# A change to a kernel

A Trainium2 kernel in raw Bass. Each change is traced through the code before it is run; then its result is given, and at the end why.

## The inputs

From the reference program:

~~~python
kernel_name = 'mk_adaln_ffn_d1_seqx_r4_86e2f0'
_drawn_inputs = setup_inputs
def setup_inputs(seed: int=0):
    np.random.seed(seed)
    _w = jnp.asarray
    def _rec_inputs():
        import jax
        import jax.numpy as jnp
        _rk = jax.random.key(seed)
        x = -7.109e-05 + 0.9999 * jax.random.normal(jax.random.fold_in(_rk, 1), (8, 256, 1024), jnp.float32)
        _lenS = 256 - jax.random.randint(jax.random.fold_in(_rk, 7), (8,), 0, max(1, 256 // 4) + 1, jnp.int32)
        _lenS2 = 256 - jax.random.randint(jax.random.fold_in(_rk, 8), (8,), 0, max(1, 256 // 4) + 1, jnp.int32)
        itok_B_0_15 = jax.random.randint(jax.random.fold_in(_rk, 11), (8,), 0, 16, jnp.int32)
        return (x, itok_B_0_15)
    x, itok_B_0_15 = _rec_inputs()
    def _L0_cond_setup():
        import jax, jax.numpy as jnp
        import numpy as np
        MAX_LORAS = 16
        IN, OUT = (1024, 1024)
        B, S = (8, 512)
        key = jax.random.key(seed)
        k1, k2, k3 = jax.random.split(key, 3)
        x = jax.random.normal(k1, (B, S, IN), dtype=jnp.float32)
        adapter_ids = jax.random.randint(k2, (B,), 0, MAX_LORAS)
        weight = jax.random.normal(k3, (MAX_LORAS, OUT, IN), dtype=jnp.float32) * 0.02
        return {'x': x, 'adapter_ids': adapter_ids, 'weight': weight}
    _L0_cond_all = _L0_cond_setup()
    _L0_cond_in = {k: v for k, v in _L0_cond_all.items() if k in ('weight',)}
    del _L0_cond_all
    def _L0_ffn_setup():
        import jax, jax.numpy as jnp
        import numpy as np
        B, L, H, Dh, M = (4, 512, 16, 64, 256)
        D = H * Dh
        key = jax.random.key(seed)
        kx, ku, kd, kp = jax.random.split(key, 4)
        x = jax.random.normal(kx, (B, L, D), dtype=jnp.float32)
        up = jax.random.normal(ku, (H, Dh, M), dtype=jnp.float32)
        down = jax.random.normal(kd, (H, M, Dh), dtype=jnp.float32)
        perm = jax.random.permutation(kp, D)
        return {'x': x, 'up': up, 'down': down, 'perm': perm}
    _L0_ffn_all = _L0_ffn_setup()
    _L0_ffn_in = {k: v for k, v in _L0_ffn_all.items() if k in ('up', 'down', 'perm')}
    del _L0_ffn_all
    return {'x': x, 'itok_B_0_15': itok_B_0_15, 'L0_cond_weight': _L0_cond_in['weight'], 'L0_ffn_up': _L0_ffn_in['up'], 'L0_ffn_down': _L0_ffn_in['down'], 'L0_ffn_perm': _L0_ffn_in['perm']}
def setup_inputs(seed=0):
    import zlib
    import numpy as np
    out = dict(_drawn_inputs(seed))
    spreads = {}
    factors = {}
    for name, (base, spread) in spreads.items():
        noise = np.random.default_rng([zlib.crc32(name.encode()), seed]).standard_normal(out[name].shape)
        drawn = base * np.exp(spread * noise) if base else spread * noise
        out[name] = jnp.asarray(drawn.astype(out[name].dtype))
    for name, factor in factors.items():
        out[name] = (out[name] * factor).astype(out[name].dtype)
    return out
~~~

## The kernel

This version passes the check below.

~~~python
from contextlib import ExitStack
import numpy as np
import concourse.bass as bass
from concourse import mybir
F32 = mybir.dt.float32
F32R = mybir.dt.float32r
I32 = mybir.dt.int32
ALU = mybir.AluOpType
ACT = mybir.ActivationFunctionType
P = 128
B, S, D = 8, 256, 1024
NW = 16
H, DH, M = 16, 64, 256
KT = D // P
OU = 256
OT = OU // P
LPB = D // OU
BC = 2
CH = B // BC
TOK = BC * S
LU = BC * LPB
FU = H // 2
MT = M // P
HALF = KT // 2
NL = B * LPB
NF = CH * FU
FIRST = [(0, 1), (1, 3), (3, 5), (5, KT)]
PIECES = len(FIRST)
X_BY_ACT = 2
WARM = 4
WRAW, WS, XS = 4, 2, 2
YS, TG, SS, HS, XR = 4, 6, 2, 2, 10
SKEW = 11
STEPS = NF + SKEW
UP_STEPS = (7, 8)
UP_HEADS = FU // len(UP_STEPS)
UP_AFTER, DOWN_AFTER = 5, 6
ROWS_AHEAD, LAG = 3, 5
def build(nc, x_cols, x_rows, w, up, down, perm, ids, out_rows):
    y_rows = nc.dram_tensor("y_rows", [CH * D, TOK], F32, kind="Internal").ap()
    ctx = ExitStack()
    with ctx:
        def sb(name, shape, dt):
            return ctx.enter_context(nc.sbuf_tensor(name, shape, dt))
        def pb(name, shape):
            return ctx.enter_context(nc.psum_tensor(name, shape, F32))
        def sem(name):
            return ctx.enter_context(nc.semaphore(name))
        ones = sb("ones", [P, TOK], F32)
        idx = sb("idx", [P, CH, FU], I32)
        w_raw = sb("w_raw", [P, WRAW, KT, OU], F32)
        w_hi = sb("w_hi", [P, WS, KT, OU], F32R)
        w_lo = sb("w_lo", [P, WS, KT, OU], F32R)
        x_raw = sb("x_raw", [P, KT, S], F32)
        x_hi = sb("x_hi", [P, XS, KT, S], F32R)
        x_lo = sb("x_lo", [P, XS, KT, S], F32R)
        up_hi = sb("up_hi", [P, FU, M], F32R)
        up_lo = sb("up_lo", [P, FU, M], F32R)
        down_sb = sb("down_sb", [P, H, MT, DH], F32)
        y_out = sb("y_out", [P, YS, OT, S], F32)
        t_raw = sb("t_raw", [P, TG, TOK], F32)
        t_hi = sb("t_hi", [P, SS, TOK], F32R)
        t_lo = sb("t_lo", [P, SS, TOK], F32R)
        hidden = sb("hidden", [P, HS, MT, 2, TOK], F32)
        rows = sb("rows", [P, XR, TOK], F32)
        up_raw = hidden[:, 0, :, :, :].rearrange("p m h t -> p (m h t)").rearrange("p (f m) -> p f m", f=FU)
        ps_y = [pb(f"ps_y{i}", [P, OT, S]) for i in range(2)]
        ps_up = [pb(f"ps_up{m}", [P, 2, TOK]) for m in range(MT)]
        ps_dn = [pb(f"ps_dn{i}", [P, TOK]) for i in range(2)]
        perm_in = sem("perm_in")
        first_w_in = [sem(f"first_w_in{n}") for n in range(PIECES)]
        first_x_in = [sem(f"first_x_in{n}") for n in range(PIECES)]
        second_w_in = [sem(f"second_w_in{n}") for n in range(2)]
        w_in = [sem(f"w_in{i}") for i in range(WRAW)]
        x_in = sem("x_in")
        up_in = sem("up_in")
        down_in = sem("down_in")
        y_parked = [sem(f"y_parked{i}") for i in range(YS)]
        t_in = [sem(f"t_in{i}") for i in range(TG)]
        rows_in = [sem(f"rows_in{i}") for i in range(XR)]
        out_written = [sem(f"out_written{i}") for i in range(XR)]
        ones_set = sem("ones_set")
        first_w_hi = sem("first_w_hi")
        first_w_lo = sem("first_w_lo")
        first_x_hi = sem("first_x_hi")
        first_x_lo = sem("first_x_lo")
        idx_ready = sem("idx_ready")
        w_hi_done = sem("w_hi_done")
        w_lo_done = sem("w_lo_done")
        x_hi_done = sem("x_hi_done")
        x_lo_done = sem("x_lo_done")
        up_hi_done = sem("up_hi_done")
        up_lo_done = sem("up_lo_done")
        lora_done = sem("lora_done")
        y_copied = sem("y_copied")
        t_hi_done = sem("t_hi_done")
        t_lo_done = sem("t_lo_done")
        up_done = sem("up_done")
        gelu_done = sem("gelu_done")
        down_done = sem("down_done")
        added = sem("added")
        block = ctx.enter_context(nc.Block(no_gpsimd_drain=True))
        def lora_of(n):
            return n if n < NL else None
        def ffn_of(n):
            return n - SKEW if n >= SKEW else None
        def w_landed(g):
            return 16 * (g // WRAW + (g % WRAW > 1))
        @block.sync
        def _(sp):
            def adapter_of(b):
                return sp.value_load(ids[0:1, b:b + 1], min_val=0, max_val=NW - 1)
            def w_rows(adapter, i, k):
                return w[bass.ds(adapter * LPB + i, 1), :, k, :].rearrange("a p k o -> (a p) k o")
            def load_w(g, adapter):
                if g == WRAW:
                    sp.wait_ge(first_w_lo, PIECES)
                elif g > WRAW:
                    sp.wait_ge(w_lo_done, 2 * (g - WRAW))
                sp.dma_start(w_raw[:, g % WRAW, :, :], w_rows(adapter, g % LPB, slice(0, KT))).then_inc(w_in[g % WRAW], 16)
            def load_x(b):
                if b == 1:
                    sp.wait_ge(first_x_lo, PIECES)
                else:
                    sp.wait_ge(x_lo_done, b - 1)
                sp.dma_start(x_raw[:, :, :], x_cols[b, :, :, :]).then_inc(x_in, 16)
            adapter = adapter_of(0)
            for n in range(PIECES):
                k = slice(*FIRST[n])
                sp.dma_start(w_raw[:, 0, k, :], w_rows(adapter, 0, k)).then_inc(first_w_in[n], 16)
                if n + 1 >= X_BY_ACT and n + 1 < PIECES:
                    k = slice(*FIRST[n + 1])
                    sp.dma_start(x_raw[:, k, :], x_cols[0, :, k, :]).then_inc(first_x_in[n + 1], 16)
            for n in range(2):
                k = slice(n * HALF, (n + 1) * HALF)
                sp.dma_start(w_raw[:, 1, k, :], w_rows(adapter, 1, k)).then_inc(second_w_in[n], 16)
            for g in range(2, NL):
                if g % LPB == 0:
                    adapter = adapter_of(g // LPB)
                load_w(g, adapter)
                if g % LPB == 3 and g // LPB + 1 < B:
                    load_x(g // LPB + 1)
                if g == UP_AFTER:
                    sp.dma_start(up_raw[:, :, :], up).then_inc(up_in, 16)
                if g == DOWN_AFTER:
                    sp.dma_start(down_sb[:, :, :, :], down).then_inc(down_in, 16)
        @block.gpsimd
        def _(pool):
            pool.dma_start(idx[:, 0, :], perm).then_inc(perm_in, 16)
            pool.wait_ge(perm_in, 16)
            for chunk in range(1, CH):
                nc.gpsimd.tensor_scalar(idx[:, chunk, :], idx[:, 0, :], D * chunk, None, ALU.add).then_inc(idx_ready, 1)
            pool.wait_ge(idx_ready, CH - 1)
            def rows_of(f):
                return bass.IndirectOffsetOnAxis(ap=idx[:, f // FU, f % FU:f % FU + 1], axis=0)
            def gather_t(f):
                chunk = f // FU
                if f % FU == 0:
                    for s in range(YS):
                        pool.wait_ge(y_parked[s], 16 * (LU // YS) * (chunk + 1))
                if f >= TG:
                    pool.wait_ge(t_lo_done, f - TG + 1)
                nc.gpsimd.indirect_dma_start(t_raw[:, f % TG, :], None, y_rows[0:D * (chunk + 1), :],
                                             rows_of(f)).then_inc(t_in[f % TG], 16)
            def gather_rows(f):
                if f >= XR:
                    pool.wait_ge(out_written[f % XR], 16 * (f // XR))
                nc.gpsimd.indirect_dma_start(rows[:, f % XR, :], None, x_rows, rows_of(f)).then_inc(rows_in[f % XR], 16)
            def scatter(f):
                pool.wait_ge(added, f + 1)
                nc.gpsimd.indirect_dma_start(out_rows, rows_of(f), rows[:, f % XR, :], None).then_inc(out_written[f % XR], 16)
            pool.wait_ge(lora_done, LU - 2)
            for f in range(ROWS_AHEAD):
                gather_rows(f)
            for f in range(NF):
                gather_t(f)
                if f + ROWS_AHEAD < NF:
                    gather_rows(f + ROWS_AHEAD)
                if f >= LAG:
                    scatter(f - LAG)
            for f in range(NF - LAG, NF):
                scatter(f)
            for s in range(XR):
                pool.wait_ge(out_written[s], 16 * ((NF - 1 - s) // XR + 1))
        @block.scalar
        def _(act):
            def w_high(g):
                if g == 1:
                    act.wait_ge(second_w_in[0], 16)
                else:
                    act.wait_ge(w_in[g % WRAW], w_landed(g))
                if g >= WS:
                    act.wait_ge(lora_done, g - WS + 1)
                for n in range(2):
                    k = slice(n * HALF, (n + 1) * HALF)
                    if g == 1 and n == 1:
                        act.wait_ge(second_w_in[1], 16)
                    nc.scalar.activation(w_hi[:, g % WS, k, :], w_raw[:, g % WRAW, k, :], ACT.Copy).then_inc(w_hi_done, 1)
            def x_high(b):
                act.wait_ge(x_in, 16 * b)
                if b >= XS:
                    act.wait_ge(lora_done, LPB * (b - XS + 1))
                nc.scalar.activation(x_hi[:, b % XS, :, :], x_raw[:, :, :], ACT.Copy).then_inc(x_hi_done, 1)
            def up_high(n):
                f = slice(n * UP_HEADS, (n + 1) * UP_HEADS)
                act.wait_ge(up_in, 16)
                nc.scalar.activation(up_hi[:, f, :], up_raw[:, f, :], ACT.Copy).then_inc(up_hi_done, 1)
            def y_copy(g):
                act.wait_ge(lora_done, g + 1)
                if g >= YS:
                    act.wait_ge(y_parked[g % YS], 16 * (g // YS))
                if g == 0:
                    nc.scalar.activation(y_out[:, 0, 0, :], ps_y[0][:, 0, :], ACT.Copy)
                    nc.scalar.activation(y_out[:, 0, 1, :], ps_dn[0][:, 0:S], ACT.Copy).then_inc(y_copied, 1)
                else:
                    nc.scalar.activation(y_out[:, g % YS, :, :], ps_y[g % 2][:, :, :], ACT.Copy).then_inc(y_copied, 1)
            def y_park(g):
                row = (g // LU) * D + (g % LPB) * OU
                tok = (g // LPB % BC) * S
                act.wait_ge(y_copied, g + 1)
                act.dma_start(y_rows[row:row + OU, tok:tok + S].rearrange("(o p) s -> p o s", o=OT),
                              y_out[:, g % YS, :, :]).then_inc(y_parked[g % YS], 16)
            def t_high(f):
                act.wait_ge(t_in[f % TG], 16 * (f // TG + 1))
                if f >= SS:
                    act.wait_ge(up_done, MT * (f - SS + 1))
                nc.scalar.activation(t_hi[:, f % SS, :], t_raw[:, f % TG, :], ACT.Copy).then_inc(t_hi_done, 1)
            def gelu(f):
                if f == 0:
                    act.wait_ge(up_lo_done, len(UP_STEPS))
                if f >= HS:
                    act.wait_ge(down_done, f - HS + 1)
                for m in range(MT):
                    act.wait_ge(up_done, MT * f + m + 1)
                    nc.scalar.activation(hidden[:, f % HS, m, :, :], ps_up[m][:, :, :], ACT.Gelu).then_inc(gelu_done, 1)
            for n in range(X_BY_ACT):
                k = slice(*FIRST[n])
                act.dma_start(x_raw[:, k, :], x_cols[0, :, k, :]).then_inc(first_x_in[n], 16)
            def first_x_high(n):
                k = slice(*FIRST[n])
                act.wait_ge(first_x_in[n], 16)
                nc.scalar.activation(x_hi[:, 0, k, :], x_raw[:, k, :], ACT.Copy).then_inc(first_x_hi, 1)
            def first_w_high(n):
                k = slice(*FIRST[n])
                act.wait_ge(first_w_in[n], 16)
                nc.scalar.activation(w_hi[:, 0, k, :], w_raw[:, 0, k, :], ACT.Copy).then_inc(first_w_hi, 1)
            for n in range(X_BY_ACT):
                first_x_high(n)
            first_w_high(0)
            for n in range(1, PIECES):
                if n >= X_BY_ACT:
                    first_x_high(n)
                first_w_high(n)
            for n in range(STEPS):
                g, f = lora_of(n), ffn_of(n)
                if g is not None:
                    if g + 1 < NL:
                        w_high(g + 1)
                    if g % LPB == 1 and g // LPB + 1 < B:
                        x_high(g // LPB + 1)
                    if g in UP_STEPS:
                        up_high(UP_STEPS.index(g))
                if n + 1 == SKEW:
                    t_high(0)
                elif f is not None and f + 1 < NF:
                    t_high(f + 1)
                if g is not None:
                    y_copy(g)
                    y_park(g)
                if f is not None:
                    gelu(f)
        @block.vector
        def _(dve):
            def w_low(g):
                for n in range(2):
                    k = slice(n * HALF, (n + 1) * HALF)
                    dve.wait_ge(w_hi_done, 2 * (g - 1) + n + 1)
                    nc.vector.tensor_tensor(w_lo[:, g % WS, k, :], w_raw[:, g % WRAW, k, :],
                                            w_hi[:, g % WS, k, :].bitcast(F32), ALU.subtract).then_inc(w_lo_done, 1)
            def x_low(b):
                dve.wait_ge(x_hi_done, b)
                nc.vector.tensor_tensor(x_lo[:, b % XS, :, :], x_raw[:, :, :], x_hi[:, b % XS, :, :].bitcast(F32),
                                        ALU.subtract).then_inc(x_lo_done, 1)
            def up_low(n):
                f = slice(n * UP_HEADS, (n + 1) * UP_HEADS)
                dve.wait_ge(up_hi_done, n + 1)
                nc.vector.tensor_tensor(up_lo[:, f, :], up_raw[:, f, :], up_hi[:, f, :].bitcast(F32),
                                        ALU.subtract).then_inc(up_lo_done, 1)
            def t_low(f):
                dve.wait_ge(t_hi_done, f + 1)
                nc.vector.tensor_tensor(t_lo[:, f % SS, :], t_raw[:, f % TG, :], t_hi[:, f % SS, :].bitcast(F32),
                                        ALU.subtract).then_inc(t_lo_done, 1)
            def add_x(f):
                dve.wait_ge(rows_in[f % XR], 16 * (f // XR + 1))
                dve.wait_ge(down_done, f + 1)
                nc.vector.tensor_tensor(rows[:, f % XR, :], ps_dn[f % 2][:, :], rows[:, f % XR, :], ALU.add).then_inc(added, 1)
            def first_x_low(n):
                k = slice(*FIRST[n])
                dve.wait_ge(first_x_hi, n + 1)
                nc.vector.tensor_tensor(x_lo[:, 0, k, :], x_raw[:, k, :], x_hi[:, 0, k, :].bitcast(F32),
                                        ALU.subtract).then_inc(first_x_lo, 1)
            def first_w_low(n):
                k = slice(*FIRST[n])
                dve.wait_ge(first_w_hi, n + 1)
                nc.vector.tensor_tensor(w_lo[:, 0, k, :], w_raw[:, 0, k, :], w_hi[:, 0, k, :].bitcast(F32),
                                        ALU.subtract).then_inc(first_w_lo, 1)
            nc.vector.memset(ones[:, :], 1.0).then_inc(ones_set, 1)
            for n in range(X_BY_ACT):
                first_x_low(n)
            first_w_low(0)
            for n in range(1, PIECES):
                if n >= X_BY_ACT:
                    first_x_low(n)
                first_w_low(n)
            for n in range(STEPS):
                g, f = lora_of(n), ffn_of(n)
                if f is not None and f > 1:
                    add_x(f - 2)
                if g is not None:
                    if g + 1 < NL:
                        w_low(g + 1)
                    if g % LPB == 1 and g // LPB + 1 < B:
                        x_low(g // LPB + 1)
                    if g in UP_STEPS:
                        up_low(UP_STEPS.index(g))
                if n + 1 == SKEW:
                    t_low(0)
                elif f is not None and f + 1 < NF:
                    t_low(f + 1)
            add_x(NF - 2)
            add_x(NF - 1)
        @block.tensor
        def _(pe):
            def warm():
                pe.wait_ge(ones_set, 1)
                for n in range(WARM):
                    nc.tensor.matmul(ps_up[0][:, 0, :], ones[:, 0:P], ones[:, :], start=True, stop=True)
            def first_lora_unit():
                accs = (ps_y[0][:, 0, :], ps_dn[0][:, 0:S])
                for n in range(PIECES):
                    ks = range(*FIRST[n])
                    pe.wait_ge(first_x_hi, n + 1)
                    pe.wait_ge(first_w_hi, n + 1)
                    for o, acc in enumerate(accs):
                        col = slice(o * P, (o + 1) * P)
                        for k in ks:
                            nc.tensor.matmul(acc, w_hi[:, 0, k, col], x_hi[:, 0, k, :], start=(k == 0), stop=False)
                    pe.wait_ge(first_x_lo, n + 1)
                    pe.wait_ge(first_w_lo, n + 1)
                    for o, acc in enumerate(accs):
                        col = slice(o * P, (o + 1) * P)
                        for k in ks:
                            nc.tensor.matmul(acc, w_hi[:, 0, k, col], x_lo[:, 0, k, :], start=False, stop=False)
                            last = nc.tensor.matmul(acc, w_lo[:, 0, k, col], x_hi[:, 0, k, :], start=False, stop=(k == KT - 1))
                last.then_inc(lora_done, 1)
            def lora_unit(g):
                b, ws = g // LPB, g % WS
                xs = b % XS
                if g % LPB == 0:
                    pe.wait_ge(x_lo_done, b)
                if g >= 2:
                    pe.wait_ge(y_copied, g - 1)
                for o in range(OT):
                    col = slice(o * P, (o + 1) * P)
                    acc = ps_y[g % 2][:, o, :]
                    for k in range(KT):
                        if o == 0 and k % HALF == 0:
                            pe.wait_ge(w_lo_done, 2 * (g - 1) + k // HALF + 1)
                        nc.tensor.matmul(acc, w_hi[:, ws, k, col], x_hi[:, xs, k, :], start=(k == 0), stop=False)
                        nc.tensor.matmul(acc, w_hi[:, ws, k, col], x_lo[:, xs, k, :], start=False, stop=False)
                        last = nc.tensor.matmul(acc, w_lo[:, ws, k, col], x_hi[:, xs, k, :], start=False, stop=(k == KT - 1))
                last.then_inc(lora_done, 1)
            def up_unit(f):
                if f == 0:
                    pe.wait_ge(up_lo_done, len(UP_STEPS))
                pe.wait_ge(t_lo_done, f + 1)
                ts = f % SS
                for m in range(MT):
                    col = slice(m * P, (m + 1) * P)
                    if f > 0:
                        pe.wait_ge(gelu_done, MT * (f - 1) + m + 1)
                    for h in range(2):
                        own = slice(h * DH, (h + 1) * DH)
                        nc.tensor.matmul(ps_up[m][:, h, :], up_hi[own, f % FU, col], t_hi[own, ts, :], start=True, stop=False)
                    for h in range(2):
                        own = slice(h * DH, (h + 1) * DH)
                        nc.tensor.matmul(ps_up[m][:, h, :], up_hi[own, f % FU, col], t_lo[own, ts, :], start=False, stop=False)
                    for h in range(2):
                        own = slice(h * DH, (h + 1) * DH)
                        last = nc.tensor.matmul(ps_up[m][:, h, :], up_lo[own, f % FU, col], t_hi[own, ts, :], start=False, stop=True)
                    last.then_inc(up_done, 1)
            def down_unit(f):
                if f == 0:
                    pe.wait_ge(down_in, 16)
                if f > 1:
                    pe.wait_ge(added, f - 1)
                for m in range(MT):
                    pe.wait_ge(gelu_done, MT * f + m + 1)
                    for h in range(2):
                        last = nc.tensor.matmul(ps_dn[f % 2][h * DH:(h + 1) * DH, :], down_sb[:, 2 * (f % FU) + h, m, :],
                                                hidden[:, f % HS, m, h, :], start=(m == 0), stop=(m == MT - 1))
                last.then_inc(down_done, 1)
            warm()
            for n in range(STEPS):
                g, f = lora_of(n), ffn_of(n)
                if g == 0:
                    first_lora_unit()
                elif g is not None:
                    lora_unit(g)
                if f is not None:
                    up_unit(f)
                    if f > 0:
                        down_unit(f - 1)
            down_unit(NF - 1)
def kernel(x, itok_B_0_15, L0_cond_weight, L0_ffn_up, L0_ffn_down, L0_ffn_perm):
    import concourse.bacc as bacc
    from concourse.bass_utils import run_bass_kernel_spmd
    x, w = np.asarray(x), np.asarray(L0_cond_weight)
    up, down = np.asarray(L0_ffn_up), np.asarray(L0_ffn_down)
    perm, ids = np.asarray(L0_ffn_perm), np.asarray(itok_B_0_15)
    arrays = {
        "x_cols": x.reshape(B, S, KT, P).transpose(0, 3, 2, 1),
        "x_rows": x.reshape(CH, BC, S, D).transpose(0, 3, 1, 2).reshape(CH * D, TOK),
        "w": w.reshape(NW * LPB, OU, KT, P).transpose(0, 3, 2, 1),
        "up": up.reshape(FU, 2, DH, M).transpose(1, 2, 0, 3).reshape(P, FU, M),
        "down": down.reshape(H, MT, P, DH).transpose(2, 0, 1, 3),
        "perm": perm.reshape(FU, P).T,
        "ids": ids.reshape(1, B),
    }
    arrays = {n: np.ascontiguousarray(a) for n, a in arrays.items()}
    nc = bacc.Bacc("TRN2", target_bir_lowering=False, num_devices=1)
    aps = [nc.dram_tensor(n, a.shape, mybir.dt.from_np(a.dtype), kind="ExternalInput").ap() for n, a in arrays.items()]
    out = nc.dram_tensor("out_rows", [CH * D, TOK], F32, kind="ExternalOutput").ap()
    build(nc, *aps, out)
    got = run_bass_kernel_spmd(nc, [arrays], core_ids=[0]).results[0]["out_rows"]
    return got.reshape(CH, D, BC, S).transpose(0, 2, 3, 1).reshape(B, S, D)
~~~

## The check

Each version is built for the chip and then run in the instruction-level simulator with its race detector on. The run must end, and the outputs must be finite and agree with the reference within bounds. A version can fail by a data race, a semaphore race, a deadlock, NaN or inf, wrong values, a read of memory that it has not written, or a refusal by the build. The simulator fills memory that was never written with NaN and refuses most reads of bytes that still belong to an earlier tile.

## Change 1, to the kernel above

~~~diff
--- before.py
+++ after.py
@@ -29,13 +29,14 @@
 X_BY_ACT = 2
 WARM = 4
 WRAW, WS, XS = 4, 2, 2
-YS, TG, SS, HS, XR = 4, 6, 2, 2, 10
-SKEW = 11
-STEPS = NF + SKEW
-UP_STEPS = (7, 8)
-UP_HEADS = FU // len(UP_STEPS)
-UP_AFTER, DOWN_AFTER = 5, 6
-ROWS_AHEAD, LAG = 3, 5
+YS, TG, SS, HS, XR = 4, 6, 2, 4, 8
+PAIR, LEAD = 2, 6
+L_GROUPS = NL // PAIR
+PAIRS = NF // PAIR
+GROUPS = PAIRS + LEAD + 1
+UP_GROUPS = (4, 5)
+UP_HEADS = FU // len(UP_GROUPS)
+UP_AFTER, DOWN_AFTER = 7, 9
 def build(nc, x_cols, x_rows, w, up, down, perm, ids, out_rows):
     y_rows = nc.dram_tensor("y_rows", [CH * D, TOK], F32, kind="Internal").ap()
     ctx = ExitStack()
@@ -46,7 +47,6 @@
             return ctx.enter_context(nc.psum_tensor(name, shape, F32))
         def sem(name):
             return ctx.enter_context(nc.semaphore(name))
-        ones = sb("ones", [P, TOK], F32)
         idx = sb("idx", [P, CH, FU], I32)
         w_raw = sb("w_raw", [P, WRAW, KT, OU], F32)
         w_hi = sb("w_hi", [P, WS, KT, OU], F32R)
@@ -63,10 +63,9 @@
         t_lo = sb("t_lo", [P, SS, TOK], F32R)
         hidden = sb("hidden", [P, HS, MT, 2, TOK], F32)
         rows = sb("rows", [P, XR, TOK], F32)
+        ones = rows[:, 0, :]
         up_raw = hidden[:, 0, :, :, :].rearrange("p m h t -> p (m h t)").rearrange("p (f m) -> p f m", f=FU)
-        ps_y = [pb(f"ps_y{i}", [P, OT, S]) for i in range(2)]
-        ps_up = [pb(f"ps_up{m}", [P, 2, TOK]) for m in range(MT)]
-        ps_dn = [pb(f"ps_dn{i}", [P, TOK]) for i in range(2)]
+        ps = [pb(f"ps{i}", [P, 2, TOK]) for i in range(4)]
         perm_in = sem("perm_in")
         first_w_in = [sem(f"first_w_in{n}") for n in range(PIECES)]
         first_x_in = [sem(f"first_x_in{n}") for n in range(PIECES)]
@@ -100,10 +99,26 @@
         down_done = sem("down_done")
         added = sem("added")
         block = ctx.enter_context(nc.Block(no_gpsimd_drain=True))
-        def lora_of(n):
-            return n if n < NL else None
-        def ffn_of(n):
-            return n - SKEW if n >= SKEW else None
+        def lora_of(j):
+            return range(PAIR * j, PAIR * (j + 1)) if j < L_GROUPS else range(0)
+        def up_of(j):
+            return range(PAIR * (j - LEAD), PAIR * (j - LEAD + 1)) if 0 <= j - LEAD < PAIRS else range(0)
+        def down_of(j):
+            return range(PAIR * (j - LEAD - 1), PAIR * (j - LEAD)) if 0 <= j - LEAD - 1 < PAIRS else range(0)
+        def up_banks(f, m):
+            j = f // PAIR + LEAD
+            return ps[2 * ((j + f) % 2) + m]
+        def down_bank(f):
+            j = f // PAIR + LEAD + 1
+            return ps[2 * (j % 2)][:, f % 2, :]
+        def y_bank(g, o):
+            if g == 0 and o == 1:
+                return ps[0][:, 0, 0:S]
+            return ps[2 * ((g // PAIR + 1) % 2) + 1][:, g % 2, o * S:(o + 1) * S]
+        def y_banks(g):
+            return ps[2 * ((g // PAIR + 1) % 2) + 1][:, g % 2, :].rearrange("p (o s) -> p o s", o=OT)
+        def split_ahead(j):
+            return L_GROUPS - 1 <= j and j + 1 - LEAD < PAIRS
         def w_landed(g):
             return 16 * (g // WRAW + (g % WRAW > 1))
         @block.sync
@@ -169,17 +184,16 @@
             def scatter(f):
                 pool.wait_ge(added, f + 1)
                 nc.gpsimd.indirect_dma_start(out_rows, rows_of(f), rows[:, f % XR, :], None).then_inc(out_written[f % XR], 16)
-            pool.wait_ge(lora_done, LU - 2)
-            for f in range(ROWS_AHEAD):
-                gather_rows(f)
-            for f in range(NF):
-                gather_t(f)
-                if f + ROWS_AHEAD < NF:
-                    gather_rows(f + ROWS_AHEAD)
-                if f >= LAG:
-                    scatter(f - LAG)
-            for f in range(NF - LAG, NF):
-                scatter(f)
+            for p in range(-2, PAIRS + 2):
+                for f in (2 * p - 4, 2 * p - 3):
+                    if 0 <= f:
+                        scatter(f)
+                for f in (2 * p + 4, 2 * p + 5):
+                    if f < NF:
+                        gather_t(f)
+                for f in (2 * p + 2, 2 * p + 3):
+                    if 0 <= f < NF:
+                        gather_rows(f)
             for s in range(XR):
                 pool.wait_ge(out_written[s], 16 * ((NF - 1 - s) // XR + 1))
         @block.scalar
@@ -210,10 +224,10 @@
                 if g >= YS:
                     act.wait_ge(y_parked[g % YS], 16 * (g // YS))
                 if g == 0:
-                    nc.scalar.activation(y_out[:, 0, 0, :], ps_y[0][:, 0, :], ACT.Copy)
-                    nc.scalar.activation(y_out[:, 0, 1, :], ps_dn[0][:, 0:S], ACT.Copy).then_inc(y_copied, 1)
+                    nc.scalar.activation(y_out[:, 0, 0, :], y_bank(0, 0), ACT.Copy)
+                    nc.scalar.activation(y_out[:, 0, 1, :], y_bank(0, 1), ACT.Copy).then_inc(y_copied, 1)
                 else:
-                    nc.scalar.activation(y_out[:, g % YS, :, :], ps_y[g % 2][:, :, :], ACT.Copy).then_inc(y_copied, 1)
+                    nc.scalar.activation(y_out[:, g % YS, :, :], y_banks(g), ACT.Copy).then_inc(y_copied, 1)
             def y_park(g):
                 row = (g // LU) * D + (g % LPB) * OU
                 tok = (g // LPB % BC) * S
@@ -227,12 +241,12 @@
                 nc.scalar.activation(t_hi[:, f % SS, :], t_raw[:, f % TG, :], ACT.Copy).then_inc(t_hi_done, 1)
             def gelu(f):
                 if f == 0:
-                    act.wait_ge(up_lo_done, len(UP_STEPS))
+                    act.wait_ge(up_lo_done, len(UP_GROUPS))
                 if f >= HS:
                     act.wait_ge(down_done, f - HS + 1)
                 for m in range(MT):
                     act.wait_ge(up_done, MT * f + m + 1)
-                    nc.scalar.activation(hidden[:, f % HS, m, :, :], ps_up[m][:, :, :], ACT.Gelu).then_inc(gelu_done, 1)
+                    nc.scalar.activation(hidden[:, f % HS, m, :, :], up_banks(f, m)[:, :, :], ACT.Gelu).then_inc(gelu_done, 1)
             for n in range(X_BY_ACT):
                 k = slice(*FIRST[n])
                 act.dma_start(x_raw[:, k, :], x_cols[0, :, k, :]).then_inc(first_x_in[n], 16)
@@ -251,24 +265,27 @@
                 if n >= X_BY_ACT:
                     first_x_high(n)
                 first_w_high(n)
-            for n in range(STEPS):
-                g, f = lora_of(n), ffn_of(n)
-                if g is not None:
-                    if g + 1 < NL:
-                        w_high(g + 1)
-                    if g % LPB == 1 and g // LPB + 1 < B:
-                        x_high(g // LPB + 1)
-                    if g in UP_STEPS:
-                        up_high(UP_STEPS.index(g))
-                if n + 1 == SKEW:
-                    t_high(0)
-                elif f is not None and f + 1 < NF:
-                    t_high(f + 1)
-                if g is not None:
-                    y_copy(g)
-                    y_park(g)
-                if f is not None:
+            w_high(1)
+            for j in range(GROUPS):
+                if j < L_GROUPS:
+                    for f in up_of(j):
+                        t_high(f)
+                    y_copy(PAIR * j)
+                    y_park(PAIR * j)
+                    if j + 1 < L_GROUPS:
+                        w_high(PAIR * (j + 1))
+                    if PAIR * j % LPB == 0 and PAIR * j // LPB + 1 < B:
+                        x_high(PAIR * j // LPB + 1)
+                    if j in UP_GROUPS:
+                        up_high(UP_GROUPS.index(j))
+                    y_copy(PAIR * j + 1)
+                    y_park(PAIR * j + 1)
+                for f in up_of(j):
                     gelu(f)
+                    if split_ahead(j):
+                        t_high(f + PAIR)
+                if j + 1 < L_GROUPS:
+                    w_high(PAIR * (j + 1) + 1)
         @block.vector
         def _(dve):
             def w_low(g):
@@ -293,7 +310,7 @@
             def add_x(f):
                 dve.wait_ge(rows_in[f % XR], 16 * (f // XR + 1))
                 dve.wait_ge(down_done, f + 1)
-                nc.vector.tensor_tensor(rows[:, f % XR, :], ps_dn[f % 2][:, :], rows[:, f % XR, :], ALU.add).then_inc(added, 1)
+                nc.vector.tensor_tensor(rows[:, f % XR, :], down_bank(f), rows[:, f % XR, :], ALU.add).then_inc(added, 1)
             def first_x_low(n):
                 k = slice(*FIRST[n])
                 dve.wait_ge(first_x_hi, n + 1)
@@ -304,7 +321,7 @@
                 dve.wait_ge(first_w_hi, n + 1)
                 nc.vector.tensor_tensor(w_lo[:, 0, k, :], w_raw[:, 0, k, :], w_hi[:, 0, k, :].bitcast(F32),
                                         ALU.subtract).then_inc(first_w_lo, 1)
-            nc.vector.memset(ones[:, :], 1.0).then_inc(ones_set, 1)
+            nc.vector.memset(ones, 1.0).then_inc(ones_set, 1)
             for n in range(X_BY_ACT):
                 first_x_low(n)
             first_w_low(0)
@@ -312,31 +329,33 @@
                 if n >= X_BY_ACT:
                     first_x_low(n)
                 first_w_low(n)
-            for n in range(STEPS):
-                g, f = lora_of(n), ffn_of(n)
-                if f is not None and f > 1:
-                    add_x(f - 2)
-                if g is not None:
-                    if g + 1 < NL:
-                        w_low(g + 1)
-                    if g % LPB == 1 and g // LPB + 1 < B:
-                        x_low(g // LPB + 1)
-                    if g in UP_STEPS:
-                        up_low(UP_STEPS.index(g))
-                if n + 1 == SKEW:
-                    t_low(0)
-                elif f is not None and f + 1 < NF:
-                    t_low(f + 1)
-            add_x(NF - 2)
-            add_x(NF - 1)
+            for j in range(GROUPS):
+                if j > 0:
+                    for f in down_of(j - 1):
+                        add_x(f)
+                if j < L_GROUPS:
+                    w_low(PAIR * j + 1)
+                    for f in up_of(j):
+                        t_low(f)
+                    if j + 1 < L_GROUPS:
+                        w_low(PAIR * (j + 1))
+                    if PAIR * j % LPB == 0 and PAIR * j // LPB + 1 < B:
+                        x_low(PAIR * j // LPB + 1)
+                    if j in UP_GROUPS:
+                        up_low(UP_GROUPS.index(j))
+                if split_ahead(j):
+                    for f in up_of(j):
+                        t_low(f + PAIR)
+            for f in down_of(GROUPS - 1):
+                add_x(f)
         @block.tensor
         def _(pe):
             def warm():
                 pe.wait_ge(ones_set, 1)
                 for n in range(WARM):
-                    nc.tensor.matmul(ps_up[0][:, 0, :], ones[:, 0:P], ones[:, :], start=True, stop=True)
+                    nc.tensor.matmul(ps[0][:, 1, :], ones[:, 0:P], ones, start=True, stop=True)
             def first_lora_unit():
-                accs = (ps_y[0][:, 0, :], ps_dn[0][:, 0:S])
+                accs = (y_bank(0, 0), y_bank(0, 1))
                 for n in range(PIECES):
                     ks = range(*FIRST[n])
                     pe.wait_ge(first_x_hi, n + 1)
@@ -358,11 +377,13 @@
                 xs = b % XS
                 if g % LPB == 0:
                     pe.wait_ge(x_lo_done, b)
-                if g >= 2:
-                    pe.wait_ge(y_copied, g - 1)
+                if g >= 2 * PAIR:
+                    pe.wait_ge(y_copied, g - 2 * PAIR + 1)
+                if up_of(g // PAIR - 1):
+                    pe.wait_ge(gelu_done, MT * (up_of(g // PAIR - 1)[0] + 1))
                 for o in range(OT):
                     col = slice(o * P, (o + 1) * P)
-                    acc = ps_y[g % 2][:, o, :]
+                    acc = y_bank(g, o)
                     for k in range(KT):
                         if o == 0 and k % HALF == 0:
                             pe.wait_ge(w_lo_done, 2 * (g - 1) + k // HALF + 1)
@@ -371,47 +392,57 @@
                         last = nc.tensor.matmul(acc, w_lo[:, ws, k, col], x_hi[:, xs, k, :], start=False, stop=(k == KT - 1))
                 last.then_inc(lora_done, 1)
             def up_unit(f):
+                j, ts = f // PAIR + LEAD, f % SS
                 if f == 0:
-                    pe.wait_ge(up_lo_done, len(UP_STEPS))
+                    pe.wait_ge(up_lo_done, len(UP_GROUPS))
+                    pe.wait_ge(y_copied, PAIR * j)
                 pe.wait_ge(t_lo_done, f + 1)
-                ts = f % SS
+                if f % PAIR == 1:
+                    if f > PAIR:
+                        pe.wait_ge(added, f - PAIR)
+                    if j < L_GROUPS:
+                        pe.wait_ge(y_copied, PAIR * (j + 1))
                 for m in range(MT):
                     col = slice(m * P, (m + 1) * P)
-                    if f > 0:
+                    if f % PAIR == 0 and f > 0:
                         pe.wait_ge(gelu_done, MT * (f - 1) + m + 1)
+                    if f % PAIR == 1 and f > PAIR:
+                        pe.wait_ge(gelu_done, MT * (f - 3) + m + 1)
+                    acc = up_banks(f, m)
                     for h in range(2):
                         own = slice(h * DH, (h + 1) * DH)
-                        nc.tensor.matmul(ps_up[m][:, h, :], up_hi[own, f % FU, col], t_hi[own, ts, :], start=True, stop=False)
+                        nc.tensor.matmul(acc[:, h, :], up_hi[own, f % FU, col], t_hi[own, ts, :], start=True, stop=False)
                     for h in range(2):
                         own = slice(h * DH, (h + 1) * DH)
-                        nc.tensor.matmul(ps_up[m][:, h, :], up_hi[own, f % FU, col], t_lo[own, ts, :], start=False, stop=False)
+                        nc.tensor.matmul(acc[:, h, :], up_hi[own, f % FU, col], t_lo[own, ts, :], start=False, stop=False)
                     for h in range(2):
                         own = slice(h * DH, (h + 1) * DH)
-                        last = nc.tensor.matmul(ps_up[m][:, h, :], up_lo[own, f % FU, col], t_hi[own, ts, :], start=False, stop=True)
+                        last = nc.tensor.matmul(acc[:, h, :], up_lo[own, f % FU, col], t_hi[own, ts, :], start=False, stop=True)
                     last.then_inc(up_done, 1)
             def down_unit(f):
                 if f == 0:
                     pe.wait_ge(down_in, 16)
-                if f > 1:
-                    pe.wait_ge(added, f - 1)
+                if f % PAIR == 0:
+                    j = f // PAIR + LEAD + 1
+                    last_read = MT * up_of(j)[0] + 1 if up_of(j) else MT * NF
+                    pe.wait_ge(gelu_done, last_read)
+                acc = down_bank(f)
                 for m in range(MT):
-                    pe.wait_ge(gelu_done, MT * f + m + 1)
                     for h in range(2):
-                        last = nc.tensor.matmul(ps_dn[f % 2][h * DH:(h + 1) * DH, :], down_sb[:, 2 * (f % FU) + h, m, :],
+                        last = nc.tensor.matmul(acc[h * DH:(h + 1) * DH, :], down_sb[:, 2 * (f % FU) + h, m, :],
                                                 hidden[:, f % HS, m, h, :], start=(m == 0), stop=(m == MT - 1))
                 last.then_inc(down_done, 1)
             warm()
-            for n in range(STEPS):
-                g, f = lora_of(n), ffn_of(n)
-                if g == 0:
-                    first_lora_unit()
-                elif g is not None:
-                    lora_unit(g)
-                if f is not None:
+            for j in range(GROUPS):
+                for g in lora_of(j):
+                    if g == 0:
+                        first_lora_unit()
+                    else:
+                        lora_unit(g)
+                for f in up_of(j):
                     up_unit(f)
-                    if f > 0:
-                        down_unit(f - 1)
-            down_unit(NF - 1)
+                for f in down_of(j):
+                    down_unit(f)
 def kernel(x, itok_B_0_15, L0_cond_weight, L0_ffn_up, L0_ffn_down, L0_ffn_perm):
     import concourse.bacc as bacc
     from concourse.bass_utils import run_bass_kernel_spmd
~~~

### Trace

1. Hunks, in the diff's order.
 - Constants: HS 2→4, XR 10→8; PAIR=2, LEAD=6, L_GROUPS=16, PAIRS=16, GROUPS=23; up splits in groups 4 and 5.
 - `ones` becomes `rows[:, 0, :]`.
 - PSUM becomes four `ps` tensors of two banks each.
 - Helpers: `lora_of`, `up_of`, `down_of`, `up_banks`, `down_bank`, `y_bank`, `y_banks`, `split_ahead`.
 - Pool: new loop over p; the `lora_done` wait is gone.
 - Scalar: y_copy and gelu use the new banks; new group loop.
 - Vector: add_x reads `down_bank`; memset of the alias; new group loop.
 - Tensor: warm goes to `ps[0][:, 1, :]`; `lora_unit`, `up_unit` and `down_unit` get new waits; the order in a group is lora, up, down.

2. Space, in bytes per partition: idx 128, w_raw 32768, w_hi and w_lo 32768, x_raw 8192, x_hi and x_lo 32768, up_hi and up_lo 16384, down_sb 8192, y_out 8192, t_raw 12288, t_hi and t_lo 8192, hidden 4·2·2·512·4 = 32768, rows 16384. The sum is 209024, against about 208 KiB, so about 3800 bytes are left. PSUM is 4·4096 = 16384, exactly eight banks. It fits.

3. Can `gather_rows(0)` overwrite `ones` while warm reads it? At p=-2 Pool runs `gather_t(0)`, which waits on all `y_parked` for chunk 0, hence on lora units 0..7. `gather_rows(0)` comes at p=-1. The Trainium skill (TensorE page) says matmuls complete in program order, so warm is finished once `lora_done` counts unit 7. The memset precedes warm through `ones_set`. The removed wait is replaced by a stronger one.

4. Do the first-unit accumulators share a bank? `y_bank(0,0)` is ps[3] bank 0, and `y_bank(0,1)` is ps[0] bank 0, while warm used ps[0] bank 1. The two interleaved groups are in separate banks, so neither start clears the other's bits. Later units do o=0 fully before o=1 within one bank, so clearing bits there leaves finished data alone.

5. Lora banks: even j uses ps[3], odd j uses ps[1]. In group 2, g=4 waits `y_copied` ≥ 1 and g=5 waits ≥ 2, which is the copy from the same bank two groups back. In group 7, g=14 writes ps[1], which `up_unit(0)` filled in group 6; `pe.wait_ge(gelu_done, MT * (up_of(g // PAIR - 1)[0] + 1))` gives 2, so both reads for f=0 are done. In group 8 the value is 6, covering f=2, whose m=1 bank was ps[3]. These reuses are ordered.

6. Weight and x splits before the ffn. Scalar order is `w_high(1)`, then in j=0 `y_copy(0)`, `w_high(2)` (needs `lora_done` 1), `x_high(1)`, `y_copy(1)`, `w_high(3)` (needs 2). Vector runs `w_low(1)`, `w_low(2)`, `x_low(1)`, then `w_low(3)` at j=1, matching the count of two per unit. `x_high(2)` at j=2 needs `lora_done` 4, already reached, and `x_in` 32; `load_x(2)` follows `load_w(7)`, which needs `w_lo_done` 6, given by `w_low(3)`. The up load follows `load_w(7)`, before groups 4 and 5 need it. No cycle through group 5.

7. Group 6 (f=0,1). Scalar takes `t_high(0)` and `t_high(1)` once chunk 0 is parked; g=0..7 were parked in groups 0..3. Vector takes `w_low(13)`, `t_low(0)`, `t_low(1)`. PE runs lora 12 and 13. `up_unit(0)` writes ps[0] and ps[1] after `y_copied` ≥ 12, which covers the copies of units 10 and 11 from ps[1]. `up_unit(1)` writes ps[2] and ps[3] after `y_copied` ≥ 14, covering units 12 and 13. For f=1, `f > PAIR` is false, so there is no `added` wait. Scalar then does `gelu(0)`, `gelu(1)` and `w_high(15)`. `down_of(6)` is `range(0)`, since 6-6-1 = -1. The group ends with `down_done` 0 and `added` 0.

8. Group 7 (f=2,3). Lora 14 and 15 pass: `gelu_done` reaches 4. `t_high(2)` needs `up_done` 2 and `t_high(3)` needs 4, both met. `up_unit(2)` writes ps[2] and ps[3] after `gelu_done` 3 and 4, the reads of f=1. It proceeds.

9. Next on PE is `up_unit(3)`. What can meet its waits? The lines are:
 `if f % PAIR == 1:` / `if f > PAIR:` / `pe.wait_ge(added, f - PAIR)`.
 With f=3 this waits for `added` ≥ 1. The sole increment of `added` is in `add_x`, and `add_x(0)` first does `dve.wait_ge(down_done, f + 1)`, that is `down_done` ≥ 1. The sole increment of `down_done` is in `down_unit`. The PE loop issues `for f in up_of(j): up_unit(f)` before `for f in down_of(j): down_unit(f)`, and `down_of(7)` = range(0, 2). So `down_unit(0)` stands behind `up_unit(3)` on the same engine, and no earlier group issued a down unit.
 PE waits for Vector, and Vector waits for an instruction that PE has not reached. Vector itself places `add_x(0)` in group 8, under `down_of(j - 1)`.

10. Is the count off only at the boundary? For f=5 in group 8 the wait is `added` ≥ 3, while the down units issued by then are 0 and 1, giving at most 2. The bank it protects, ps[2] for f=5, was last read by `add_x(0)` and `add_x(1)`, so the needed count is 2 and the written one is one too many. For f=3 the needed count is 0. The excess is present at every odd f above 2, and the first occurrence already stops PE.

11. Could another engine release it? Pool scatters need `added`; Scalar stops at `gelu(3)`, needing `up_done` 7, after `gelu(2)`; Sync later starves on `w_lo_done`. None increments `added` or `down_done`.

12. Remaining places. `down_unit(0)` would wait `gelu_done` ≥ 5, the m=0 read of f=2 from ps[2], its own bank, and that also covers hidden slots 0 and 1. With XR=8, the `gather_rows` wait on `out_written` at f=8 (p=3) follows `scatter(0)` at p=2. `up_raw` in hidden slot 0 is guarded by `up_lo_done` ≥ 2 before `gelu(0)`. No race appears before group 7.

13. Weighing: the wait in `up_unit(3)` is unsatisfiable on every schedule and is met before any doubtful access. The forecast is a hang in group 7, with PE waiting on `added` ≥ 1 and Vector unable to get past `down_done` ≥ 1.

Verdict before the run: it deadlocks (chance of passing: 2 in 100).

### Result

The version deadlocked.

~~~text
DeadlockException: Deadlock detected!
simulate(): machine quiescent with 8 timeline(s) still parked — deadlock:
  Core 0: DVE waits for PE, PE waits for DVE.
  Core 0: DVE is stuck at I-1527 (TensorTensor, kernel.py:313): down_done (Sem162) is 0 and must be >= 1. PE I-2647 (Matmult, kernel.py:432) would add 1, but comes 17 instructions after I-2628, where PE is stuck; 31 more instructions would add to it.
  Core 0: PE is stuck at I-2628 (EventSemaphore, just before kernel.py:414): added (Sem163) is 0 and must be >= 1. DVE I-1527 (TensorTensor, kernel.py:313) would add 1, but DVE is stuck at it; 31 more instructions would add to it.
  Core 0: SP is stuck at I-4115 (FusedRegOps, just before kernel.py:135): w_lo_done (Sem151) is 32 and must be >= 34. DVE I-1532 (TensorTensor, kernel.py:295) would add 1, but comes 3 instructions after I-1527, where DVE is stuck; 29 more instructions would add to it.
  Core 0: PL is stuck at I-502 (RegisterMove, just before kernel.py:186): added (Sem163) is 0 and must be >= 1. DVE I-1527 (TensorTensor, kernel.py:313) would add 1, but DVE is stuck at it; 31 more instructions would add to it.
  Core 0: ACT is stuck at I-1046 (Activation, kernel.py:249): up_done (Sem160) is 6 and must be >= 7. PE I-2634 (Matmult, kernel.py:420) would add 1, but comes 6 instructions after I-2628, where PE is stuck; 57 more instructions would add to it.
~~~

## Trying a fix

Steps 9 and 10 found it. PE's stop at I-2628, `added` 0 against 1, is `pe.wait_ge(added, f - PAIR)` at `f = 3`; DVE's I-1527 is `add_x(0)`, missing `down_done` 1. The count must be `f - PAIR - 1`, and `f = 3` needs none.

~~~diff
--- before.py
+++ after.py
@@ -399,6 +399,6 @@
                 pe.wait_ge(t_lo_done, f + 1)
                 if f % PAIR == 1:
-                    if f > PAIR:
-                        pe.wait_ge(added, f - PAIR)
+                    if f > 2 * PAIR:
+                        pe.wait_ge(added, f - PAIR - 1)
                     if j < L_GROUPS:
                         pe.wait_ge(y_copied, PAIR * (j + 1))
~~~

`up_unit(3)` now passes and `down_unit(0)` and `down_unit(1)` follow. `up_unit(5)` waits for `added` 2, exactly the reads of `ps[2]` by `add_x(0)` and `add_x(1)`; `up_unit(7)` waits for 4 before it reuses `ps[0]`. The new risk is a race or stall in the later groups, which the hang hid. The bank reuses, the hidden slots, the Pool order and the last group recount cleanly, so a pass is likely. Chance of passing: 90 in 100.

The patched version passed the check.

The run confirms that the cycle is gone and that the later groups, which the hang hid, finish with correct values in the simulator; the patched version was not run on a chip. The patch cures the fault. It keeps the grouping and the bank sharing, and its count is that of the adds up to the last one that read the reused PSUM tensor. The code shows no other place to mend.

## Why change 1 failed

The rule comes from the code: a wait must not need an increment that depends on work the same engine issues later.

Before the change `up_unit` had no wait on `added`, because `ps_up` and `ps_dn` were separate. The wait `pe.wait_ge(added, f - 1)` stood in `down_unit(f)`, and `down_unit(f - 2)`, which feeds the last add it counts, was already issued.

A chip would hang too, since the waits are in the program (not run).

The trace in hindsight. The forecast of a hang was right, and steps 9 and 10 decided it: step 9 gives the order on PE, and step 10 the needed `added` counts, 0 for f = 3 and 2 for f = 5. The message agrees with step 11 on Scalar, Sync and Pool. The patched version differs only in the `added` wait, and its pass agrees with what steps 2 to 8 and 12 say of bank reuse, the `ones` alias and space, in the simulator.

To carry over. When units are regrouped so that an engine issues several producers before the consumers' feeders, recount each back-pressure wait at its first use. The value must be reachable without any work that the same engine issues after the wait, and must be at least the count at the last reader of the reused bank, unless another wait already covers that reader.
